# A change to a kernel

A Trainium2 kernel in raw Bass for eight cores. Each change is traced through the code before it is run; then its result is given, and at the end why.

## The inputs

The reference program's inputs, by name, type and shape, before any split over the cores:

~~~text
x: float32 [64, 256, 256]
ctx_1024: float32 [64, 120, 256]
mask_BxSxS2_bf1: bool [64, 256, 120]
g_xattn: float32 [1]
g_ffn: float32 [1]
L0_xattn_Wk: float32 [256, 256]
L0_xattn_bk: float32 [256]
L0_xattn_Wq: float32 [256, 256]
L0_xattn_bq: float32 [256]
L0_xattn_Wv: float32 [256, 256]
L0_xattn_bv: float32 [256]
L0_xattn_Wo: float32 [256, 256]
L0_xattn_bo: float32 [256]
L0_ffn_w_router: float32 [256, 16]
L0_ffn_w_fc: float32 [16, 256, 128]
L0_ffn_w_gate: float32 [16, 256, 128]
L0_ffn_w_proj: float32 [16, 128, 256]
~~~

## The kernel

This version passes the check below. Parts that the changes do not touch are left out, as marked.

~~~python
from contextlib import ExitStack
import numpy as np
import concourse.bass as bass
from concourse import mybir
F32 = mybir.dt.float32
F32R = mybir.dt.float32r
BF16 = mybir.dt.bfloat16
U8 = mybir.dt.uint8
U32 = mybir.dt.uint32
ACT = mybir.ActivationFunctionType
ALU = mybir.AluOpType
AX = mybir.AxisListType.X
CORES = 8
ROWS = 64
B, T, C, S2, H = ROWS // CORES, 256, 256, 120, 16
P = 128
HD = C // H
TT = T // P
CC = C // P
E, K, HE = 16, 2, 128
CAP = K * T // E
GB = 4
GROUPS = B // GB
# ... lines 24 to 31 left out
QCH = SLOTS // P
EPC = P // CAP
LAST = B - 1
GATHERED = 5
COLLECTED = B - GATHERED
# ... lines 37 to 41 left out
        self.sem, self.names = sem, names
    def upto(self, name, n=0):
        return n * len(self.names) + self.names.index(name) + 1
def build(nc, x, ctx_in, mask, g_x, g_f, Wk, bk, Wq, bq, Wv, bv, Wo, bo, w_r, w_fc, w_gate, w_proj,
          c_ident, c_upper, c_causal, c_iota, c_first, c_shift, out):
    st = ExitStack()
    with st:
# ... lines 49 to 52 left out
        def steps(name, names):
            return Steps(sem(name), names.split())
        back_rows = sb("back_rows", [P, QCH * C])
        wo = back_rows[:, 0:CC * C].rearrange("p (c n) -> p c n", c=CC)
        wq, wkv = sb("wq", [P, 2, CC, C], F32R), sb("wkv", [P, 2, CC, 2 * C], F32R)
        wr = sb("wr", [P, CC, 2 * E])
        wg, wf = sb("wg", [P, E, CC, HE]), sb("wf", [P, E, CC, HE])
        wp = sb("wp", [P, E, C])
        biases = sb("biases", [P, QCH, C])
        bqb, bkb, bvb, bob = (biases[:, j] for j in range(QCH))
        tg_x, tg_f = sb("tg_x", [P, 1]), sb("tg_f", [P, 1])
# ... lines 64 to 67 left out
        causal, allow = (back_rows[:, CC * C + j * TT * S2:CC * C + (j + 1) * TT * S2].rearrange("p (t k) -> p t k", t=TT) for j in range(2))
# ... lines 69 to 71 left out
        xin = sb("xin", [P, 2, TT, C])
        in_rows = sb("in_rows", [P, QCH * C])
# ... lines 74 to 80 left out
        turn_rows = sb("turn_rows", [P, K, TT, C])
# ... lines 82 to 91 left out
        xb = sb("xb", [P, 2, TT, C])
        kf = in_rows[0:S2, 2 * CC * S2:2 * CC * S2 + C]
# ... lines 94 to 96 left out
        rows_qy = sb("rows_qy", [P, 2, TT, C])
# ... lines 98 to 106 left out
        x1 = sb("x1", [P, B, TT, C])
# ... lines 108 to 110 left out
        xn2 = sb("xn2", [P, GB, TT, C])
# ... lines 112 to 122 left out
        xh, xl = sb("xh", [P, GB, TT, C], F32R), sb("xl", [P, GB, TT, C], F32R)
        th = sb("th", [P, 2, 2, P])
        hid = sb("hid", [P, E, P])
        first_xnT = x1[:, LAST].rearrange("p t c -> p (t c)").rearrange("p (c t) -> p c t", c=CC)
# ... lines 127 to 132 left out
        comb = [by_expert(xn2[:, 2 * m:2 * m + 2].rearrange("p b t c -> p (b t c)")) for m in range(COLLECTED - 1)]
        comb.append(by_expert(biases[:, :, :].rearrange("p j c -> p (j c)")))
        kbd_rows = kbd_all[:, :]
        combT = ([qT[:, 0:QCH], qT[:, QCH:2 * QCH]],
# ... lines 137 to 141 left out
        staged_rows = sb("staged", [P, QCH, C])
        staged = (staged_rows[:, :, :], chunks(flat_rows(yu, 2)), biases[:, :, :], chunks(back_rows[:, :]))
        x2T_rows = (staged_rows[:, :, :].rearrange("p q c -> p (q c)"), hid[:, E // 2:E, :].rearrange("p e n -> p (e n)"))
        x2T = [half[:, s * CC * T:(s + 1) * CC * T].rearrange("p (c t) -> p c t", c=CC) for half in x2T_rows for s in range(2)]
        in_dram = [nc.dram_tensor(f"outputs{n}", [SLOTS, C], F32, kind="Internal").ap() for n in range(GATHERED)]
        gathered = [a[:, :, :, :] for a in (xin, rows_qy, xb, turn_rows)] + [in_rows[:, :].rearrange("p (k t c) -> p k t c", k=K, t=TT)]
        ps = {f: [st.enter_context(nc.psum_tensor(f"ps_{f}{j}", [P, 512], F32)) for j in range(2)]
              for f in ("in", "max", "score", "out")}
        score_banks = ps["score"] + ps["max"]
        masked = lambda b, u: b >= 1 and u >= 4
        rank_bank = (ps["in"][1], ps["score"][0])
        norm_bank = lambda b: ps["in"][0] if b < LAST else ps["out"][0]
        slot_banks = (ps["in"], ps["max"])
        hidden_banks = ps["score"] + ps["in"]
        collect_banks = ps["in"] + ps["score"][:1]
        ident_in, wk_in, wv_in, wq_in, bk_in, bq_in, bv_in = (sem(n) for n in "ident_in wk_in wv_in wq_in bk_in bq_in bv_in".split())
        causal_in, shift_in, gates_in, back_in, experts_in = (sem(n) for n in "causal_in shift_in gates_in back_in experts_in".split())
        x_in, c_in, m_in = ([sem(f"{n}{j}") for j in range(2)] for n in ("x_in", "c_in", "m_in"))
        staged_out, rows_in = ([sem(f"{n}{j}") for j in range(m)] for n, m in (("staged_out", STAGED), ("rows_in", ROWS_KEPT)))
        out_done = sem("out_done")
        dve_c = steps("dve_c", "idents tbo")
        act_c = steps("act_c", "k_hi q_hi v_hi gates shift")
        gps_c = steps("gps_c", "ones scales zeros k_lo q_lo v_lo")
        pe_first = steps("pe_first", "k v")
        gps_r = steps("gps_r", "cast allow maskneg")
        gps_a = steps("gps_a", "veps rstd")
        gps_x = steps("gps_x", "xb")
        gps_d = steps("gps_d", "veps rstd")
        dve_r = steps("dve_r", "any row")
# ... lines 171 to 174 left out
        gps_l = steps("gps_l", "cl")
# ... lines 176 to 187 left out
        dve_d = steps("dve_d", "rd0 rd1 y0 y1 x1 stats aggr xn2")
# ... lines 189 to 192 left out
        dve_t = steps("dve_t", "gm sub sc1 wm1 oh1 p2 m2 eq2 sc2 wm2 oh2 gs rk posd gr at slot sum idx w1 w2")
# ... lines 194 to 198 left out
        act_m = steps("act_m", "xe00 xe01 xe10 xe11 xe20 xe21 xe30 " + of_pairs("th"))
        pe_m = steps("pe_m", " ".join(f"ds{b}0 ds{b}1" for b in range(GB)) + " " + of_pairs("gf"))
        pe_o = steps("pe_o", "pj0 pj1")
        act_o = steps("act_o", "oe0 oe1")
        dve_g = steps("dve_g", "first fin")
        dve_x = steps("dve_x", "take")
        gps_m = steps("gps_m", "comb")
        pe_w = steps("pe_w", "cT0 cT1")
        act_w = steps("act_w", "cT0 cT1")
        dve_l = steps("dve_l", "wl0 wl1")
# ... lines 209 to 214 stand in the diff
                                        for m in range(3))
        IDENT = [(ident[:, :], c_ident)]
        KEYS = ((staged_k, by_row(Wk)), wk_in), ((bkb[:, :], bk.partition_broadcast(P)), bk_in)
        QUERIES = ((staged_q, by_row(Wq)), wq_in), ((bqb[:, :], bq.partition_broadcast(P)), bq_in)
        VALUES = ((staged_v, by_row(Wv)), wv_in), ((bvb[:, :], bv.partition_broadcast(P)), bv_in)
        CAUSAL = [(causal[:, :, :], c_causal)]
        SHIFT = [(staged_shift, c_shift)]
        GATES = [(tg_x[:, :], g_x.partition_broadcast(P)), (tg_f[:, :], g_f.partition_broadcast(P)),
                 (bob[:, :], bo.partition_broadcast(P)), (staged_upper, c_upper)]
        BACK = [(wo[:, :, :], by_row(Wo)), (wr[:, :, 0:E], by_row(w_r)),
# ... lines 225 to 232 left out
        def _(sp):
            def load(n):
                sp.dma_start(xin[:, n], x[n].rearrange("(t p) c -> p t c", p=P)).then_inc(x_in[n], 16)
                sp.dma_start(msk[:, n], mask[n].rearrange("(t p) k -> p t k", p=P)).then_inc(m_in[n], 16)
                sp.dma_start(cin[:, n], ctx_in[n]).then_inc(c_in[n], 16)
            def store(n):
                sp.wait_ge(dve_g.sem, dve_g.upto("fin", n))
                sp.dma_start(out[n].rearrange("(t p) c -> p t c", p=P), x1[:, n]).then_inc(out_done, 16)
            def table(entries, landed):
                for dst, src in entries:
                    sp.dma_start(dst, src).then_inc(landed, 16)
            sp.dma_start(xin[:, 0], x[0].rearrange("(t p) c -> p t c", p=P)).then_inc(x_in[0], 16)
            table(IDENT, ident_in)
            sp.dma_start(cin[:, 0], ctx_in[0]).then_inc(c_in[0], 16)
            for entry, landed in KEYS[:1] + QUERIES[:1] + KEYS[1:]:
                table([entry], landed)
            sp.dma_start(msk[:, 0], mask[0].rearrange("(t p) k -> p t k", p=P)).then_inc(m_in[0], 16)
# ... lines 250 to 253 left out
            table(GATES, gates_in)
            table(SHIFT, shift_in)
            table(BACK, back_in)
            for m, entry in enumerate(EXPERTS):
                if m % 3 == 0:
                    sp.wait_ge(act_a.sem, act_a.upto("khi", m // 3 + 1))
                    for landed in (x_in, m_in, c_in):
                        sp.wait_ge(landed[(m // 3) % 2], 16 * (m // 6 + 2))
                table([entry], experts_in)
            for n in range(GATHERED):
                sp.wait_ge(act_o.sem, act_o.upto("oe1", n))
# ... lines 265 to 271 stand in the diff
                s = b % 2
                gp.wait_ge(m_in[s], 16 * (b // 2 + 1))
                if b >= 1:
                    gp.wait_ge(dve_r.sem, dve_r.upto("any", b - 1))
                    gp.wait_ge(gps_r.sem, gps_r.upto("maskneg", b - 1))
                nc.gpsimd.tensor_tensor(held_gp[:, :], epst[:, :], power[:, :], ALU.mult)
                nc.gpsimd.tensor_copy(allow[:, :, :], msk[:, s]).then_inc(gps_r.sem, 1)
                gp.wait_ge(gps_r.sem, gps_r.upto("cast", b))
                nc.gpsimd.tensor_tensor(allow[:, :, :], allow[:, :, :], causal[:, :, :], ALU.mult).then_inc(gps_r.sem, 1)
            def mask_rows(b):
                s = b % 2
                gp.wait_ge(dve_r.sem, dve_r.upto("any", b))
                if b >= 2:
                    gp.wait_ge(pe_b.sem, pe_b.upto("shT1", b - 2))
# ... lines 286 to 290 left out
            def scale_in(b):
                gp.wait_ge(dve_n.sem, dve_n.upto("aggr", b))
                nc.gpsimd.tensor_tensor(veps[:, :], mv[:, :, 1], epst[:, :], ALU.add).then_inc(gps_a.sem, 1)
                gp.wait_ge(gps_a.sem, gps_a.upto("veps", b))
                nc.gpsimd.tensor_tensor(rstd[:, :], veps[:, :], power[:, :], ALU.pow).then_inc(gps_a.sem, 1)
            def low_context(b):
                gp.wait_ge(act_l.sem, act_l.upto("cT", b - 1))
                nc.gpsimd.tensor_tensor(cT[:, 1], cin[:, b % 2], cT[:, 0], ALU.subtract).then_inc(gps_l.sem, 1)
            def with_bias(b):
                s = b % 2
                gp.wait_ge(x_in[s], 16 * (b // 2 + 1))
                if b >= 2:
                    gp.wait_ge(dve_d.sem, dve_d.upto("x1", b - 2))
                nc.gpsimd.tensor_tensor(xb[:, s], xin[:, s], bob[:, :].unsqueeze(1).broadcast_to([P, TT, C]),
                                        ALU.add).then_inc(gps_x.sem, 1)
            def scale_out(b):
                gp.wait_ge(dve_d.sem, dve_d.upto("aggr", b))
                nc.gpsimd.tensor_tensor(veps2[:, :], mv2[:, :, 1], epst[:, :], ALU.add).then_inc(gps_d.sem, 1)
                gp.wait_ge(gps_d.sem, gps_d.upto("veps", b))
                nc.gpsimd.tensor_tensor(rstd2[:, :], veps2[:, :], power[:, :], ALU.pow).then_inc(gps_d.sem, 1)
            def low_half(b):
                gp.wait_ge(act_h.sem, act_h.upto("xh", b))
                nc.gpsimd.tensor_tensor(xl[:, b % GB], xn2[:, b % GB], xh[:, b % GB], ALU.subtract).then_inc(gps_h.sem, 1)
            def weigh(m):
                gp.wait_ge(dve_x.sem, dve_x.upto("take", m))
                for t in range(TT):
                    ins = nc.gpsimd.tensor_tensor(comb[m][:, t], comb[m][:, t], pk[:, t, GB - COLLECTED + m, :].unsqueeze(2)
                                                  .broadcast_to([P, E, CAP]), ALU.mult)
                ins.then_inc(gps_m.sem, 1)
            def gather(n):
                g, b, rows = n // GB, n % GB, gathered[n % ROWS_KEPT]
                gp.wait_ge(dve_t.sem, dve_t.upto("idx", g))
                gp.wait_ge(staged_out[n % STAGED], 16 * (n // STAGED + 1))
                if n >= ROWS_KEPT:
                    gp.wait_ge(dve_g.sem, dve_g.upto("fin", n - ROWS_KEPT))
                for t in range(TT):
                    for k in range(K):
                        nc.gpsimd.indirect_dma_start(rows[:, k, t, :], None, in_dram[n][:, :], bass.IndirectOffsetOnAxis(
                            ap=idx[:, g, t, k, b:b + 1], axis=0)).then_inc(rows_in[n % ROWS_KEPT], 16)
            def step(b):
                prev, nxt, nxt2 = b >= 1, b + 1 < B, b + 2 < B
                if nxt2 and b != 1:
                    allowed(b + 2)
                if prev:
                    scale_out(b - 1)
                if nxt2 and b == 1:
                    allowed(b + 2)
# ... lines 338 to 350 stand in the diff
            gp.wait_ge(gps_c.sem, gps_c.upto("scales"))
            nc.gpsimd.memset(vext[:, :, :, HD + 1:2 * HD], 0.0)
            nc.gpsimd.memset(vext[:, :, :, HD:HD + 1], 1.0)
            nc.gpsimd.memset(wr[:, :, E:2 * E], 0.0)
            nc.gpsimd.memset(kbd_all[:, :].bitcast(F32), 0.0).then_inc(gps_c.sem, 1)
            scale_in(0)
            gp.wait_ge(causal_in, 16 * len(CAUSAL))
            allowed(0)
            mask_rows(0)
            gp.wait_ge(act_c.sem, act_c.upto("q_hi"))
            gp.wait_ge(dve_a.sem, dve_a.upto("qlo1", 0))
            nc.gpsimd.tensor_tensor(wkv[:, 1, :, 0:C], staged_k, wkv[:, 0, :, 0:C], ALU.subtract).then_inc(gps_c.sem, 1)
            nc.gpsimd.tensor_tensor(wq[:, 1], staged_q, wq[:, 0], ALU.subtract).then_inc(gps_c.sem, 1)
            scale_in(1)
            gp.wait_ge(act_c.sem, act_c.upto("v_hi"))
            gp.wait_ge(dve_a.sem, dve_a.upto("xn", 1))
            nc.gpsimd.tensor_tensor(wkv[:, 1, :, C:2 * C], staged_v, wkv[:, 0, :, C:2 * C], ALU.subtract).then_inc(gps_c.sem, 1)
            low_context(1)
            allowed(1)
            mask_rows(1)
            gp.wait_ge(dve_c.sem, dve_c.upto("tbo"))
            with_bias(0)
            for b in range(B + 1):
                step(b)
# ... lines 375 to 383 stand in the diff
            weigh(2)
            gp.wait_ge(pe_m.sem, pe_m.upto("gf7", GROUPS - 1))
            gather(3)
            gp.wait_ge(pe_o.sem, pe_o.upto("pj1", GATHERED + 1))
            gather(GB)
        @block.scalar
        def _(act):
            def load(n):
                s, b = n % 2, n - 2
                act.wait_ge(gps_x.sem, gps_x.upto("xb", b))
                act.dma_start(xin[:, s], x[n].rearrange("(t p) c -> p t c", p=P)).then_inc(x_in[s], 16)
# ... lines 395 to 398 left out
                else:
                    act.wait_ge(gps_l.sem, gps_l.upto("cl", b - 1))
                act.dma_start(cin[:, s], ctx_in[n]).then_inc(c_in[s], 16)
            def store(m):
                act.wait_ge(dve_f.sem, dve_f.upto("fin", m))
                n = GATHERED + m
                act.dma_start(out[n].rearrange("(t p) c -> p t c", p=P), x1[:, n]).then_inc(out_done, 16)
# ... lines 406 to 441 left out
            def turn_k(b):
                act.wait_ge(pe_a.sem, pe_a.upto("kTa", b))
                blk = ps["score"][0][:, 0:4 * S2].rearrange("p (g k) -> p g k", g=4)
# ... lines 445 to 467 left out
            def high_half(b):
                act.wait_ge(dve_d.sem, dve_d.upto("xn2", b))
                if b >= GB:
                    act.wait_ge(pe_m.sem, pe_m.upto(f"ds{GB - 1}{CC - 1}", 0))
                nc.scalar.copy(xh[:, b % GB], xn2[:, b % GB]).then_inc(act_h.sem, 1)
# ... lines 473 to 477 left out
            def gates(g):
                for u in range(E // 2):
# ... lines 480 to 484 left out
                    if g == 0 and u == 1:
                        norm_turned(LAST)
# ... lines 487 to 492 left out
                    if g == 1 and u == 5:
                        weights_turned(0)
            def weights_turned(m):
                for f in range(2):
                    act.wait_ge(pe_w.sem, pe_w.upto(f"cT{f}", m))
                    nc.scalar.copy(combT[m][0][:, 2 * f:2 * f + 2, :], ps["max"][f][:, :]
                                   .rearrange("p (q t) -> p q t", q=2)).then_inc(act_w.sem, 1)
# ... lines 500 to 507 left out
            def step(b):
                prev, cur, nxt = b >= 1, b < B, b + 1 < B
                if nxt:
# ... lines 511 to 514 left out
                if b + 2 < B:
# ... lines 516 to 520 left out
                if nxt:
# ... lines 522 to 529 left out
                if nxt:
# ... lines 531 to 540 left out
                if nxt:
# ... lines 542 to 546 left out
                if nxt:
# ... lines 548 to 550 left out
                if nxt:
                    turn_q(b + 1, 1)
                if b + 2 < B:
# ... lines 554 to 561 left out
            nc.scalar.copy(wkv[:, 0, :, 0:C], staged_k).then_inc(act_c.sem, 1)
# ... lines 563 to 570 left out
            nc.scalar.copy(wkv[:, 0, :, C:2 * C], staged_v).then_inc(act_c.sem, 1)
            split_context(1)
            act.wait_ge(gates_in, 16 * len(GATES))
            nc.scalar.activation(tg_x[:, :], tg_x[:, :], ACT.Tanh)
            nc.scalar.activation(tg_f[:, :], tg_f[:, :], ACT.Tanh).then_inc(act_c.sem, 1)
            for b in range(B + 1):
                step(b)
            gates(0)
            for n in range(GB - 1):
                outputs(n)
            for b in range(GB):
                slots_filled(1, b)
            outputs(GB - 1)
            gates(1)
# ... lines 585 to 595 stand in the diff
            heads = lambda a: a.rearrange("p (h d) -> p h d", h=H)
            def moments(b, src, st_, mv_, done):
                for t in range(TT):
                    ins = V.bn_stats(st_[:, t, :], src[:, t, :])
                ins.then_inc(done.sem, 1)
                dve.wait_ge(done.sem, done.upto("stats", b))
                V.memset(held[:, :], 0.0)
                for t in range(TT):
                    ins = V.bn_aggr(mv_[:, t, :], st_[:, t, :])
                ins.then_inc(done.sem, 1)
            def normed(src, mv_, rs_, dst):
                for t in range(TT):
                    ins = V.tensor_scalar(dst[:, t, :], src[:, t, :], mv_[:, t, 0:1], rs_[:, t:t + 1],
                                          ALU.subtract, ALU.mult)
# ... lines 610 to 619 left out
            def rows(b):
# ... lines 621 to 626 left out
                V.tensor_scalar(qscale[:, s], anyk[:, s], HD ** -0.5, None, ALU.mult).then_inc(dve_r.sem, 1)
            def maxima(b, units):
                s = b % 2
                for u in units:
                    t, quad = divmod(u, 4)
                    dve.wait_ge(pe_b.sem, pe_b.upto(f"max{u}", b))
                    V.tensor_reduce(shiftq[:, s, t, quad // 2, 4 * (quad % 2):4 * (quad % 2) + 4],
                                    score_banks[u % 4][:, 0:4 * SP2].rearrange("p (h k) -> p h k", h=4),
                                    AX, ALU.max).then_inc(dve_b.sem, 1)
# ... lines 636 to 639 left out
            def bias_k(b):
# ... lines 641 to 646 left out
                V.tensor_tensor(kf[:, :], bank[0:S2, 0:C], bkb[0:S2, :], ALU.add).then_inc(dve_a.sem, 1)
            def bias_v(b):
# ... lines 649 to 652 left out
                V.tensor_tensor(vext[:, b % 2, :, 0:HD], heads(bank[0:S2, C:2 * C]), heads(bvb[0:S2, :]),
                                ALU.add).then_inc(dve_v.sem, 1)
# ... lines 655 to 658 left out
            def bias_q(b):
# ... lines 660 to 662 left out
                V.tensor_tensor(qf[:, :, :], ps["in"][1][:, :].rearrange("p (t c) -> p t c", t=TT),
                                bqb[:, :].unsqueeze(1).broadcast_to([P, TT, C]), ALU.add).then_inc(dve_a.sem, 1)
            def split_q(b):
# ... lines 666 to 668 left out
                V.tensor_scalar(qcat[:, 1, :, 0:4:2, :], heads(qf[:, 1, :]).unsqueeze(2).broadcast_to([P, H, 2, HD]),
                                scale, None, ALU.mult).then_inc(dve_a.sem, 1)
                for t in range(TT):
# ... lines 672 to 675 left out
                    for r in (1, 3):
                        ins = V.scalar_tensor_tensor(qcat[:, t, :, r, :], heads(qf[:, t, :]), qscale[:, b % 2, t:t + 1],
                                                     qcat[:, t, :, 0, :], ALU.mult, ALU.subtract)
                    ins.then_inc(dve_a.sem, 1)
            def turn_k(b):
                dve.wait_ge(pe_a.sem, pe_a.upto("kTb", b))
                blk = ps["score"][1][:, 0:4 * S2].rearrange("p (g k) -> p g k", g=4)
                V.tensor_copy(kbd[0:QK, 8:16:2, 0:S2], blk[0:QK])
                V.tensor_copy(kbd[QK:P, 9:16:2, 0:S2], blk[QK:P]).then_inc(dve_k.sem, 1)
            def heads_normed(b):
                yh = [bank[:, :].rearrange("p (h d) -> p h d", h=H) for bank in ps["out"]]
                for t in range(TT):
                    dve.wait_ge(pe_d.sem, pe_d.upto(f"yn{t}", b))
                    V.reciprocal(rden[:, t, :], yh[t][:, :, HD]).then_inc(dve_d.sem, 1)
                for t in range(TT):
                    dve.wait_ge(dve_d.sem, dve_d.upto(f"rd{t}", b))
                    V.tensor_tensor(heads(y[:, t, :]), yh[t][:, :, 0:HD],
                                    rden[:, t, :].unsqueeze(2).broadcast_to([P, H, HD]), ALU.mult).then_inc(dve_d.sem, 1)
            def residual(b):
                dve.wait_ge(pe_d.sem, pe_d.upto("wo", b))
                dve.wait_ge(gps_x.sem, gps_x.upto("xb", b))
                V.scalar_tensor_tensor(x1[:, b], ps["out"][1][:, :].rearrange("p (t c) -> p t c", t=TT), tg_x[:, 0:1],
                                       xb[:, b % 2], ALU.mult, ALU.add).then_inc(dve_d.sem, 1)
                dve.wait_ge(dve_d.sem, dve_d.upto("x1", b))
                moments(b, x1[:, b], stat2, mv2, dve_d)
            def norm_again(b):
                dve.wait_ge(dve_d.sem, dve_d.upto("aggr", b))
# ... lines 703 to 705 left out
                normed(x1[:, b], mv2, rstd2, xn2[:, b % GB]).then_inc(dve_d.sem, 1)
# ... lines 707 to 714 left out
            def choose_first(g):
# ... lines 716 to 720 left out
                V.scalar_tensor_tensor(rows_of(eq[:, :, :, :]), rows_of(glog[:, g]), 0.0, early, ALU.is_equal,
                                       ALU.mult).then_inc(dve_t.sem, 1)
# ... lines 723 to 726 left out
            def choose_second(g):
                dve.wait_ge(dve_t.sem, dve_t.upto("oh1", g))
                dve.wait_ge(act_t.sem, act_t.upto("gex", g))
                V.scalar_tensor_tensor(tiles_of(p2[:, :, :, :]), tiles_of(oh[:, :, 0]), -2.0, tiles_of(prob[:, :, :, :]),
                                       ALU.mult, ALU.add).then_inc(dve_t.sem, 1)
# ... lines 732 to 736 left out
                V.tensor_tensor(rows_of(eq[:, :, :, :]), rows_of(eq[:, :, :, :]), early, ALU.mult).then_inc(dve_t.sem, 1)
# ... lines 738 to 741 left out
                V.tensor_reduce(gs[:, :, :], prob[:, :, :, :], AX, ALU.add).then_inc(dve_t.sem, 1)
            def positions(g):
                dve.wait_ge(pe_t.sem, pe_t.upto("rk", g))
                flat = lambda a: a.rearrange("p t k b e -> p (t k b e)")
                V.tensor_tensor(flat(rk[:, :, :, :, :]), flat(oh[:, :, :, :, :]), rank_bank[g][:, 0:TT * K * GB * E],
                                ALU.mult).then_inc(dve_t.sem, 1)
                dve.wait_ge(dve_t.sem, dve_t.upto("rk", g))
                V.tensor_tensor(posd[:, :, :, :], rk[:, :, 0], rk[:, :, 1], ALU.add).then_inc(dve_t.sem, 1)
# ... lines 750 to 754 left out
            def indices(g):
                rows = lambda a: a.rearrange("p t k b e -> p (t k b) e")
                V.tensor_tensor(rows(at[:, :, :, :, :]), rows(oh[:, :, :, :, :]),
                                base[:, :].unsqueeze(1).broadcast_to([P, TT * K * GB, E]), ALU.mult).then_inc(dve_t.sem, 1)
                flat = lambda a: a.rearrange("p t k b e -> p (t k b e)")
                dve.wait_ge(dve_t.sem, dve_t.upto("at", g))
                V.scalar_tensor_tensor(flat(at[:, :, :, :, :]), flat(rk[:, :, :, :, :]), float(CAP), flat(at[:, :, :, :, :]),
                                       ALU.min, ALU.add).then_inc(dve_t.sem, 1)
                dve.wait_ge(dve_t.sem, dve_t.upto("slot", g))
                V.tensor_reduce(isum[:, :, :, :].rearrange("p t k b -> p (t k b)"), rows(at[:, :, :, :, :]), AX,
                                ALU.add).then_inc(dve_t.sem, 1)
                dve.wait_ge(dve_t.sem, dve_t.upto("sum", g))
                V.tensor_copy(idx[:, g], isum[:, :, :, :]).then_inc(dve_t.sem, 1)
                V.tensor_scalar(wk[:, g, :, 0], gr[:, :, :], tg_f[:, 0:1], None, ALU.mult).then_inc(dve_t.sem, 1)
                V.scalar_tensor_tensor(wk[:, g, :, 1], gr[:, :, :], tg_f[:, 0:1], m2[:, :, :], ALU.mult,
                                       ALU.mult).then_inc(dve_t.sem, 1)
            def weights():
                g = GROUPS - 1
                V.tensor_tensor(ohs[:, :, :, :], oh[:, :, 0], oh[:, :, 1], ALU.add).then_inc(dve_w.sem, 1)
                V.tensor_tensor(prob[:, :, :, :], prob[:, :, :, :], per_e(gr), ALU.mult).then_inc(dve_w.sem, 1)
                dve.wait_ge(dve_w.sem, dve_w.upto("prob"))
                V.tensor_tensor(pk[:, :, :, :], prob[:, :, :, :], ohs[:, :, :, :], ALU.mult).then_inc(dve_w.sem, 1)
                V.tensor_scalar(posc[:, :, :, :], posd[:, :, :, :], float(CAP), None, ALU.min).then_inc(dve_w.sem, 1)
            slot = iota[:, :].unsqueeze(1).broadcast_to([P, E, CAP])
            def dispatch(g, b):
                if b >= 2:
                    dve.wait_ge(pe_m.sem, pe_m.upto(f"ds{b - 2}1", g))
                elif g == 0:
                    for t in range(TT):
                        dve.wait_ge(pe_a.sem, pe_a.upto(f"qT{t}b", LAST))
# ... lines 785 to 789 left out
            def taken(m):
                dve.wait_ge(dve_w.sem, dve_w.upto("posc"))
                if m == COLLECTED - 1:
                    dve.wait_ge(staged_out[2], 16)
                dve.wait_ge(gps_h.sem, gps_h.upto("xl", LAST))
                for t in range(TT):
                    ins = V.tensor_tensor(comb[m][:, t], slot, posc[:, t, GB - COLLECTED + m, :].unsqueeze(2)
                                          .broadcast_to([P, E, CAP]), ALU.is_equal)
                ins.then_inc(dve_x.sem, 1)
# ... lines 799 to 803 left out
            def hidden(g, u):
# ... lines 805 to 807 left out
                V.scalar_tensor_tensor(th[:, u % 2], th[:, u % 2], 1.0, gate, ALU.add, ALU.mult).then_inc(dve_m.sem, 1)
                dve.wait_ge(dve_m.sem, dve_m.upto(f"ga{u}", g))
                V.scalar_tensor_tensor(hid[:, 2 * u:2 * u + 2, :], th[:, u % 2], 0.5, lin,
                                       ALU.mult, ALU.mult).then_inc(dve_m.sem, 1)
            def low_weights(m):
                for f in range(2):
                    dve.wait_ge(act_w.sem, act_w.upto(f"cT{f}", m))
                    hi, lo = (half[:, 2 * f:2 * f + 2, :] for half in combT[m])
# ... lines 816 to 823 left out
            def add_rows(n):
                rows = gathered[n % ROWS_KEPT]
                dve.wait_ge(rows_in[n % ROWS_KEPT], 16 * TT * K * (n // ROWS_KEPT + 1))
                for k in range(K):
                    if k:
                        dve.wait_ge(dve_g.sem, dve_g.upto("first", n))
                    for t in range(TT):
                        ins = V.scalar_tensor_tensor(x1[:, n, t, :], rows[:, k, t, :], wk[:, n // GB, t, k, n % GB:n % GB + 1],
                                                     x1[:, n, t, :], ALU.mult, ALU.add)
                    ins.then_inc(dve_g.sem, 1)
            def final(m):
                n = GATHERED + m
# ... lines 836 to 841 stand in the diff
            def gated_bias():
                dve.wait_ge(gates_in, 16 * len(GATES))
                V.tensor_copy(upper[:, :], staged_upper)
                dve.wait_ge(act_c.sem, act_c.upto("gates"))
                V.tensor_scalar(bob[:, :], bob[:, :], tg_x[:, 0:1], None, ALU.mult).then_inc(dve_c.sem, 1)
            def step(b):
                prev, cur, nxt, nxt2 = b >= 1, b < B, b + 1 < B, b + 2 < B
                if cur:
                    maxima(b, (0, 1))
                if nxt:
                    low_inputs(b + 1)
# ... lines 853 to 855 left out
                if cur:
                    maxima(b, (2, 3))
# ... lines 858 to 861 left out
                if nxt:
                    bias_k(b + 1)
                    bias_v(b + 1)
                if cur:
                    maxima(b, (4, 5))
                    maxima(b, (6, 7))
                if nxt:
# ... lines 869 to 871 left out
                if nxt:
                    bias_q(b + 1)
                if nxt2:
# ... lines 875 to 877 left out
                if nxt:
                    split_q(b + 1)
                if nxt2:
                    moments_in(b + 2)
                if b == LAST:
# ... lines 883 to 885 left out
                if nxt:
# ... lines 887 to 889 left out
                if nxt2:
# ... lines 891 to 902 left out
            V.tensor_scalar(bigident[:, :], ident[:, :], BIG, None, ALU.mult).then_inc(dve_c.sem, 1)
# ... lines 904 to 912 left out
            for b in range(B):
                step(b)
            step(B)
# ... lines 916 to 918 left out
            residual(LAST)
            norm_again(LAST)
            for u in range(E // 2):
                hidden(0, u)
                if u == 0:
                    sums(0)
                    indices(0)
                if u == 3:
                    logits(GROUPS - 1)
                    choose_first(1)
            choose_second(1)
            positions(1)
            for b in range(GB):
                dispatch(1, b)
                if b == 1:
# ... lines 934 to 947 stand in the diff
            low_weights(1)
            low_outputs(0)
            add_rows(1)
# ... lines 951 to 962 stand in the diff
            def project_first(w, m):
                for c in range(CC):
                    ins = mm(ps["out"][m][0:S2, m * C:(m + 1) * C], cin[:, 0, c, :], w[:, c, :], start=c == 0, stop=c == CC - 1)
                return ins
            def turn_inputs(b):
                in0 = ps["in"][0]
                if b == 0:
                    pe.wait_ge(c_in[0], 16)
                    pe.wait_ge(wk_in, 16)
                    project_first(staged_k, 0).then_inc(pe_first.sem, 1)
                    pe.wait_ge(ident_in, 16 * len(IDENT))
# ... lines 974 to 980 left out
            def keep_warm(n):
                for _ in range(n):
                    mm(ps["max"][0][:, :].rearrange("p (a b) -> p a b", b=P), ones[:, :],
                       ones[:, :].unsqueeze(1).broadcast_to([P, 4, P]), start=True, stop=True)
            THREE = ((0, 0), (1, 0), (0, 1))
            def project_kv(b):
                pe.wait_ge(gps_l.sem, gps_l.upto("cl", b - 1))
                pe.wait_ge(dve_a.sem, dve_a.upto("xl", b))
                pairs = [(c, x, w) for x, w in THREE for c in range(CC)]
                for n, (c, x, w) in enumerate(pairs):
                    ins = mm(ps["in"][0][0:S2, :], cT[:, x, c, :], wkv[:, w, c, :], start=n == 0, stop=n == len(pairs) - 1)
                ins.then_inc(pe_a.sem, 1)
            def project_q(b, t):
                pe.wait_ge(dve_a.sem, dve_a.upto("xl", b))
                pairs = [(c, x, w) for x, w in THREE for c in range(CC)]
                for n, (c, x, w) in enumerate(pairs):
                    ins = mm(ps["in"][1][:, t * C:(t + 1) * C], xnT[:, x, c, t * P:(t + 1) * P], wq[:, w, c, :],
# ... lines 998 to 1001 left out
            def turn_k(b):
                pe.wait_ge(dve_a.sem, dve_a.upto("klo", b))
                for f in range(2):
                    if b >= 1:
                        pe.wait_ge(act_s.sem, act_s.upto(f"e{4 + f}", b - 1))
                    for g in range(4):
                        ins = tr(ps["score"][f][:, g * S2:(g + 1) * S2].bitcast(F32R),
# ... lines 1009 to 1023 left out
            def maxima(b, units):
                s = b % 2
                pe.wait_ge(gps_r.sem, gps_r.upto("maskneg", b))
                pe.wait_ge(dve_k.sem, dve_k.upto("kTb", b))
                for u in units:
                    t, quad = divmod(u, 4)
                    bank = score_banks[u % 4]
                    if quad == 0:
                        pe.wait_ge(act_a.sem, act_a.upto(f"qT{t}b", b))
                    if masked(b, u):
                        pe.wait_ge(act_f.sem, act_f.upto(f"mask{u}", b - 1))
                    elif u >= 4:
                        pe.wait_ge(dve_b.sem, dve_b.upto(f"max{u - 4}", b))
                    elif u < 2:
                        pe.wait_ge(act_a.sem, act_a.upto("kTa", b))
                    elif b >= 1:
                        pe.wait_ge(act_s.sem, act_s.upto(f"e{u + 4}", b - 1))
                    if not masked(b, u):
                        mm(bank[:, 0:4 * SP2].rearrange("p (h k) -> p h k", h=4), bigident[:, :],
                           maskneg[:, s, t, :].unsqueeze(1).broadcast_to([P, 4, SP2]), start=True, stop=False)
                    for p in range(2):
                        g = 2 * quad + p
                        ins = mm(bank[:, p * 2 * SP2:(p + 1) * 2 * SP2], qT[:, g, t * P:(t + 1) * P],
                                 kbd[:, HP * g:HP * (g + 1), :].rearrange("p h k -> p (h k)"), start=False, stop=p == 1,
                                 skip_group_check=masked(b, u))
                    ins.then_inc(pe_b.sem, 1)
# ... lines 1050 to 1055 left out
            def scores(b, units):
                for u in units:
# ... lines 1058 to 1064 left out
                    for p in range(2):
                        h = 2 * u + p
                        dst = bank[0:S2, p * T:(p + 1) * T]
                        mm(dst, kbd[:, h, 0:S2], qT[:, u, :], start=True, stop=False)
                        ins = mm(dst, shift[:, h % MH, :], shiftT[:, h // MH, :], start=False, stop=True)
                    ins.then_inc(pe_s.sem, 1)
            def values(b, f):
                for g in (2 * f, 2 * f + 1):
                    bank = ps["out"][f]
                    if g == 2 and b >= 1:
                        pe.wait_ge(dve_d.sem, dve_d.upto("x1", b - 1))
# ... lines 1076 to 1078 left out
                    for j in range(4):
                        ins = mm(bank[32 * j:32 * (j + 1), (g % 2) * T:(g % 2 + 1) * T], vext[:, b % 2, 4 * g + j, :],
# ... lines 1081 to 1089 left out
            def turn_heads(b):
                pe.wait_ge(dve_d.sem, dve_d.upto("y1", b))
# ... lines 1092 to 1095 left out
            def attend(b):
                pe.wait_ge(act_d.sem, act_d.upto("yT", b))
                for t in range(TT):
                    for c in range(CC):
                        ins = mm(ps["out"][1][:, t * C:(t + 1) * C], yT[:, c, t * P:(t + 1) * P], wo[:, c, :],
                                 start=c == 0, stop=c == CC - 1)
                ins.then_inc(pe_d.sem, 1)
            def turn_normed(b):
                pe.wait_ge(dve_d.sem, dve_d.upto("xn2", b))
                if b + 2 < B:
                    pe.wait_ge(dve_v.sem, dve_v.upto("v", b + 2))
                for c in range(CC):
                    for t in range(TT):
                        ins = tr(norm_bank(b)[:, c * T + t * P:c * T + (t + 1) * P], xn2[:, b % GB, t, c * P:(c + 1) * P],
                                 ident[:, :])
                ins.then_inc(pe_d.sem, 1)
            def logits(g):
                pe.wait_ge(act_d.sem, act_d.upto("x2T", g * GB + GB - 1))
                for c in range(CC):
                    for b in range(GB):
                        ins = mm(ps["out"][1][2 * E * b:2 * E * (b + 1), 0:T], wr[:, c, :], x2T[b][:, c, :],
# ... lines 1117 to 1123 left out
            def rank(g):
                pe.wait_ge(dve_t.sem, dve_t.upto("oh2", g))
                if g == 0:
                    pe.wait_ge(act_a.sem, act_a.upto("qT1b", LAST))
                else:
                    pe.wait_ge(dve_m.sem, dve_m.upto("hid4", g - 1))
                for t in range(TT):
                    for k in range(K):
                        dst = rank_bank[g][:, (t * K + k) * GB * E:(t * K + k + 1) * GB * E]
                        upto = [(upper, t, k)] + [(ones, v, k) for v in range(t)] + [(ones, v, 0) for v in range(TT) if k]
                        for n, (tri, v, c) in enumerate(upto):
                            ins = mm(dst, tri[:, :], oh[:, v, c].rearrange("p b e -> p (b e)"), start=n == 0,
                                     stop=n == len(upto) - 1)
                ins.then_inc(pe_t.sem, 1)
            def dispatch(g, b):
                pe.wait_ge(gps_h.sem, gps_h.upto("xl", g * GB + b))
                for t in range(TT):
                    pe.wait_ge(dve_p.sem, dve_p.upto(f"disp{b}{t}", g))
                    for c in range(CC):
                        if t == 0:
                            if b >= 2:
                                pe.wait_ge(act_m.sem, act_m.upto(f"xe{b - 2}{c}", g))
                            elif g == 0 and b == 0:
                                pe.wait_ge(act_a.sem, act_a.upto(f"qT1{'ab'[c]}", LAST))
                                pe.wait_ge(act_d.sem, act_d.upto("x2T", LAST - 1))
                            elif g == 0:
                                pe.wait_ge(act_s.sem, act_s.upto(f"e{6 + c}", LAST))
# ... lines 1151 to 1156 left out
                        for n, half in enumerate((xh, xl)):
                            ins = mm(slot_banks[b % 2][c][:, :], half[:, b, t, c * P:(c + 1) * P],
# ... lines 1159 to 1162 left out
            def hidden(g, u):
# ... lines 1164 to 1169 left out
                for p in range(2):
                    for m, w in enumerate((wg, wf)):
                        for c in range(CC):
                            ins = mm(hidden_banks[u % 4][:, (2 * p + m) * P:(2 * p + m + 1) * P], w[:, 2 * u + p, c, :],
                                     xe[:, c, 2 * u + p, :], start=c == 0, stop=c == CC - 1)
                ins.then_inc(pe_m.sem, 1)
            def turn_weights(m):
                pe.wait_ge(gps_m.sem, gps_m.upto("comb", m))
                for f in range(2):
                    if m:
                        pe.wait_ge(dve_l.sem, dve_l.upto(f"wl{f}", m - 1))
                    for q in range(2):
                        for t in range(TT):
                            ins = tr(ps["max"][f][:, q * T + t * P:q * T + (t + 1) * P],
                                     comb[m][:, t].rearrange("p e s -> p (e s)")[:, (2 * f + q) * P:(2 * f + q + 1) * P],
                                     ident[:, :])
                    ins.then_inc(pe_w.sem, 1)
            def outputs(n):
                g, b = n // GB, n % GB
                for f in range(2):
# ... lines 1190 to 1194 left out
                        pe.wait_ge(act_o.sem, act_o.upto(f"oe{f}", n - 1))
                    if n > GATHERED:
                        pe.wait_ge(dve_o.sem, dve_o.upto(f"ol{f}", n - 1 - GATHERED))
                    for e in range(8 * f, 8 * f + 8):
                        j, q = e % EPC, e // EPC
                        ins = mm(ps["out"][f][j * CAP:(j + 1) * CAP, (q % 2) * C:(q % 2 + 1) * C],
                                 hid[:, e, b * CAP:(b + 1) * CAP], wp[:, e, :], start=True, stop=True)
                    ins.then_inc(pe_o.sem, 1)
            def collect(m):
                pe.wait_ge(dve_l.sem, dve_l.upto("wl1", m))
                pe.wait_ge(dve_o.sem, dve_o.upto("ol1", m))
                pairs = [(q, w, o) for w, o in THREE for q in range(QCH)]
                for t in range(TT):
# ... lines 1208 to 1227 stand in the diff
                    project_kv(b + 1)
                maxima(b, (4, 5))
                if prev:
                    turn_heads(b - 1)
                if nxt:
                    project_q(b + 1, 0)
                maxima(b, (6, 7))
                if prev:
                    attend(b - 1)
                shifts(b)
                if nxt:
# ... lines 1239 to 1242 left out
                if nxt:
# ... lines 1244 to 1249 left out
                if nxt:
                    turn_q(b + 1, 0)
                values(b, 1)
                if nxt:
# ... lines 1254 to 1260 left out
            for t in range(TT):
                for c in range(CC):
                    ins = mm(ps["in"][1][:, t * C:(t + 1) * C], first_xnT[:, c, t * P:(t + 1) * P], staged_q[:, c, :],
# ... lines 1264 to 1269 left out
            for b in range(B):
                step(b)
            dispatch(0, 0)
            heads_turned(LAST)
            dispatch(0, 1)
            turn_heads(LAST)
            dispatch(0, 2)
            dispatch(0, 3)
            attend(LAST)
            for u in range(E // 2):
                hidden(0, u)
                if u == 1:
                    turn_normed(LAST)
                if u == 2:
                    logits(GROUPS - 1)
                if u == 3:
# ... lines 1286 to 1292 stand in the diff
            outputs(GB - 1)
            for u in range(E // 2):
                hidden(1, u)
                if u == 5:
                    turn_weights(0)
# ... lines 1298 to 1305 stand in the diff
            collect(2)
_INS = ["x", "ctx_1024", "mask_BxSxS2_bf1", "g_xattn", "g_ffn", "L0_xattn_Wk", "L0_xattn_bk", "L0_xattn_Wq",
        "L0_xattn_bq", "L0_xattn_Wv", "L0_xattn_bv", "L0_xattn_Wo", "L0_xattn_bo", "L0_ffn_w_router",
        "L0_ffn_w_fc", "L0_ffn_w_gate", "L0_ffn_w_proj"]
_BY_BATCH = ("x", "ctx_1024", "mask_BxSxS2_bf1")
def _constants():
    n = np.arange(P)
    shift = np.zeros((P, MH, S2), np.float32)
    for j in range(MH):
        shift[j, j, :] = -1.0
        shift[MH + np.arange(S2), j, np.arange(S2)] = BIG
# ... lines 1317 to 1325 left out
def kernel(**inputs):
# ... lines 1327 to 1336 left out
    per_core = [{**{n: a[B * c:B * (c + 1)] for n, a in split.items()}, **shared} for c in range(CORES)]
    args = [nc.dram_tensor(n, per_core[0][n].shape, mybir.dt.from_np(per_core[0][n].dtype), kind="ExternalInput").ap()
            for n in [f"in_{name}" for name in _INS] + list(_constants())]
    out = nc.dram_tensor("out", (B, T, C), F32, kind="ExternalOutput").ap()
# ... lines 1341 to 1343 left out
~~~

## The check

Each version is built for the chip and then run in the instruction-level simulator with its race detector on. The run must end, and the outputs must be finite and agree with the reference within bounds. A version can fail by a data race, a semaphore race, a deadlock, NaN or inf, wrong values, a read of memory that it has not written, or a refusal by the build. The simulator fills memory that was never written with NaN and refuses most reads of bytes that still belong to an earlier tile. The race detector takes semaphore waits and drains, with what follows from them, as order. Queue order serves between TensorE's matmuls and transposes, except in the row-tile case below; on another engine it does not order a compute instruction's write after an earlier compute instruction's read, whatever the distance. It also counts as data races, when nothing orders them, two engines on one PSUM bank and 32-partition quadrant, reads included; two matmuls from different row tiles of one tiling mode into one bank and quadrant; and two Pool instructions in which different Q7 cores both read or both write the same 16 partitions, the cores being counted from each operand's start partition. A wait on an engine's compute instruction covers its earlier compute instructions. Most reads of SBUF or PSUM bytes last written under another tensor's name are refused, padding included.

## Change 1, to the kernel above

~~~diff
--- before.py
+++ after.py
@@ -209,6 +209,7 @@
         dve_o = steps("dve_o", "ol0 ol1")
         pe_c = steps("pe_c", "cl")
         dve_f = steps("dve_f", "fin")
+        pe_z, dve_z = steps("pe_z", "cl0 cl1"), steps("dve_z", "fin0 fin1")
         by_row = lambda w: w.rearrange("(c p) n -> p c n", p=P)
         staged_shift, staged_upper = work[:, 0:MH * S2], work[:, 1024:1024 + P]
         staged_k, staged_v, staged_q = (work[:, (4 + m) * CC * C:(5 + m) * CC * C].rearrange("p (c n) -> p c n", c=CC)
@@ -265,7 +266,7 @@
                 sp.dma_start(in_dram[n].rearrange("(q p) c -> p q c", p=P), staged[n % STAGED]).then_inc(staged_out[n % STAGED], 16)
             for n in range(GATHERED):
                 store(n)
-            sp.wait_ge(out_done, 16 * B)
+            sp.wait_ge(out_done, 16 * (B + 1))
         @block.gpsimd
         def _(gp):
             def allowed(b):
@@ -338,13 +339,18 @@
                 if nxt2:
                     scale_in(b + 2)
                     gp.wait_ge(dve_a.sem, dve_a.upto("xn", b + 2))
+                if b == GB + 1:
+                    gp.wait_ge(dve_t.sem, dve_t.upto("oh1", 0))
+                if nxt and not nxt2:
+                    gp.wait_ge(dve_d.sem, dve_d.upto("xn2", b - 1))
                 if nxt:
                     with_bias(b + 1)
+                if nxt2:
+                    low_context(b + 2)
                 if 2 <= b < GB + 2:
                     low_half(b - 2)
                 if nxt2:
                     mask_rows(b + 2)
-                    low_context(b + 2)
             nc.gpsimd.memset(ones[:, :], 1.0).then_inc(gps_c.sem, 1)
             nc.gpsimd.memset(power[:, :], -0.5)
             nc.gpsimd.memset(epst[:, :], EPS).then_inc(gps_c.sem, 1)
@@ -375,9 +381,9 @@
             for b in range(GB, B):
                 low_half(b)
             gather(0)
-            weigh(0)
             gp.wait_ge(pe_m.sem, pe_m.upto(f"ds{GB - 1}{CC - 1}", GROUPS - 1))
             gather(1)
+            weigh(0)
             weigh(1)
             gp.wait_ge(pe_m.sem, pe_m.upto("gf3", GROUPS - 1))
             gather(2)
@@ -585,11 +591,14 @@
             outputs(GB)
             weights_turned(1)
             outputs(GATHERED)
+            weights_turned(2)
             outputs(GATHERED + 1)
-            weights_turned(2)
             outputs(GATHERED + 2)
-            for m in range(COLLECTED):
+            for m in range(COLLECTED - 1):
                 store(m)
+            for t in range(TT):
+                act.wait_ge(dve_z.sem, dve_z.upto(f"fin{t}"))
+                act.dma_start(out[LAST].rearrange("(t p) c -> p t c", p=P)[:, t, :], x1[:, LAST, t, :]).then_inc(out_done, 16)
         @block.vector
         def _(dve):
             V = nc.vector
@@ -836,6 +845,11 @@
                 dve.wait_ge(pe_c.sem, pe_c.upto("cl", m))
                 V.scalar_tensor_tensor(x1[:, n], collect_banks[m][:, :].rearrange("p (t c) -> p t c", t=TT),
                                        tg_f[:, 0:1], x1[:, n], ALU.mult, ALU.add).then_inc(dve_f.sem, 1)
+            def last_final():
+                for t in range(TT):
+                    dve.wait_ge(pe_z.sem, pe_z.upto(f"cl{t}"))
+                    V.scalar_tensor_tensor(x1[:, LAST, t, :], collect_banks[COLLECTED - 1][:, t * C:(t + 1) * C], tg_f[:, 0:1],
+                                           x1[:, LAST, t, :], ALU.mult, ALU.add).then_inc(dve_z.sem, 1)
             def tables():
                 dve.wait_ge(back_in, 16 * len(BACK))
                 V.tensor_scalar(base[:, :], first[:, :], -float(CAP), float(E * CAP - 1), ALU.mult, ALU.add)
@@ -934,14 +948,15 @@
                     sums(1)
                     indices(1)
                     weights()
-                if b >= 2:
-                    taken(b - 2)
             slots_filled(1)
+            taken(0)
             for u in range(E // 2):
                 hidden(1, u)
                 if u == 1:
+                    taken(1)
+                if u == 3:
                     taken(2)
-                if u == 3:
+                if u == 4:
                     add_rows(0)
                 if u == 6:
                     low_weights(0)
@@ -951,12 +966,12 @@
             low_outputs(1)
             low_weights(2)
             add_rows(2)
+            add_rows(3)
             low_outputs(2)
             final(0)
-            add_rows(3)
+            add_rows(GB)
             final(1)
-            add_rows(GB)
-            final(2)
+            last_final()
         @block.tensor
         def _(pe):
             mm, tr = nc.tensor.matmul, nc.tensor.transpose
@@ -1208,20 +1223,26 @@
                     for n, (q, w, o) in enumerate(pairs):
                         ins = mm(collect_banks[m][:, t * C:(t + 1) * C], combT[m][w][:, q, t * P:(t + 1) * P],
                                  oe[m][o][:, q, :], start=n == 0, stop=n == len(pairs) - 1)
-                ins.then_inc(pe_c.sem, 1)
+                    if m == COLLECTED - 1:
+                        ins.then_inc(pe_z.sem, 1)
+                if m < COLLECTED - 1:
+                    ins.then_inc(pe_c.sem, 1)
             def step(b):
                 prev, nxt = b >= 1, b + 1 < B
                 maxima(b, (0, 1))
                 if b == 0:
                     pe.wait_ge(wv_in, 16)
                     project_first(staged_v, 1).then_inc(pe_first.sem, 1)
-                if b == LAST:
-                    rank(0)
                 if nxt:
                     turn_inputs(b + 1)
+                else:
+                    maxima(b, (2, 3))
                 if prev:
                     heads_turned(b - 1)
-                maxima(b, (2, 3))
+                if nxt:
+                    maxima(b, (2, 3))
+                else:
+                    rank(0)
                 if b == 0:
                     pe.wait_ge(gps_c.sem, gps_c.upto("v_lo"))
                 if nxt:
@@ -1286,7 +1307,7 @@
                     turn_logits(GROUPS - 1)
             for n in range(GB - 1):
                 outputs(n)
-                if n == 0:
+                if n == 1:
                     rank(1)
             for b in range(GB):
                 dispatch(1, b)
@@ -1298,8 +1319,8 @@
             outputs(GB)
             turn_weights(1)
             outputs(GATHERED)
+            turn_weights(2)
             outputs(GATHERED + 1)
-            turn_weights(2)
             collect(0)
             outputs(GATHERED + 2)
             collect(1)
~~~

### Trace

1. The diff, hunk by hunk.
 - Semaphores `pe_z` (cl0, cl1) and `dve_z` (fin0, fin1) are added.
 - SP's last wait on `out_done` goes from 16·B to 16·(B+1).
 - Pool `step`: two waits are added before `with_bias` (`oh1` at b = 5, `xn2` at b = 6), and `low_context(b + 2)` moves ahead of `low_half` and `mask_rows`.
 - Pool tail: `weigh(0)` moves behind `gather(1)`.
 - Scalar tail: `weights_turned(2)` moves ahead of `outputs(6)`; the store of row block 7 becomes two DMAs on `dve_z`.
 - Vector: `last_final` is added, working on halves of `collect_banks[2]` and `x1[:, 7, t]`.
 - Vector tail: the `taken` calls move to after `slots_filled(1)` and to u = 1 and u = 3; `add_rows(0)` moves to u = 4.
 - Vector end: `add_rows(3)` and `add_rows(4)` move earlier, and `final(2)` becomes `last_final()`.
 - Tensor: `collect(2)` increments `pe_z` after each t.
 - Tensor `step`: at b = 7, `maxima(2,3)` goes before `heads_turned(6)` and `rank(0)` after it.
 - Tensor tail: `rank(1)` moves behind `outputs(1)`, and `turn_weights(2)` ahead of `outputs(6)`.

2. Do the store counts agree? SP stores n = 0 to 4, five DMAs. Scalar's `store(m)` for m = 0 and 1 covers n = 5 and 6. The new loop issues two more for row block 7. That is 5 + 2 + 2 = 9 DMAs at 16 each, 144, and 16·(8+1) = 144. The count agrees.

3. Can the new Pool waits close a cycle? At b = 6 Pool waits for `xn2` of block 5. That needs `rstd2` of block 5, which `scale_out(5)` produces at the top of the same Pool step, and `xb` of block 5, which step 4's `with_bias(5)` produced. The inputs for block 7 were issued in Pool step 5 (`low_context(7)`, `scale_in(7)`). Printed producers therefore lie ahead of the wait. At b = 5 the wait for `oh1` of group 0 rests on `choose_first(0)`, whose call line is left out. No printed line makes it depend on `with_bias(6)`, and no cycle is shown.

4. Does the earlier `low_context` lose an order? It waits for `cT` of the preceding block from Scalar, exactly as before; its own wait travels with it. It is separated only from `low_half` and `mask_rows`, which write other names. This closes.

5. Do the moved `weigh` and `taken` calls stall? `taken(0)` on Vector needs `posc` from `weights()`, traced before it, and `xl` of block 7. Pool waits for `ds31` of group 1, runs `gather(1)`, then `weigh(0)` on `take` 0. Tensor's `turn_weights(0)` at u = 5 waits for `comb` 0. Vector reaches `taken(0)` after `slots_filled(1)`, before `hidden(1, 0)`, so it is not held by u = 5. Pool then does `weigh(1)` (take 1, Vector u = 1), waits for gf3, does `gather(2)`, and `weigh(2)` needs take 2, issued at Vector u = 3. Vector's `taken(2)` waits for `staged_out[2]` at 16, an SP store of output block 2, long issued. No circular wait.

6. Does the new tail order of Tensor, Scalar and Vector run? Tensor: outputs(5), turn_weights(2), outputs(6), collect(0), outputs(7), collect(1), collect(2). `turn_weights(2)` waits for `wl0` and `wl1` of m = 1, and Vector's `low_weights(1)` stands before `low_outputs(0)`. Scalar does `weights_turned(1)`, outputs(5), `weights_turned(2)`, outputs(6). `outputs(6)` on Tensor needs `ol` of 0, given by `low_outputs(0)`. `outputs(7)` needs `ol` of 1, and `low_outputs(1)` precedes `low_weights(2)`. `add_rows(3)` needs `gather(3)`, held only for gf7. `add_rows(4)` needs `gather(4)`, held for `pj1` of block 6 and `fin` of block 0, from `add_rows(0)` at u = 4. The order completes.

7. Does Tensor's block-7 step still issue `maxima(2,3)` once? With b = 7, `nxt` is false, so the first `else` runs it and the second branch runs `rank(0)` instead. With b below 7 only the second runs it. It is called once either way. `rank(0)` goes into `ps["in"][1]` behind its printed waits; the lines of `heads_turned` are left out, so that bank relation cannot be followed further.

8. Are `last_final`'s operands legal? `V.scalar_tensor_tensor` has one PSUM tensor input, a half bank of 256 fp32, plus `x1[:, 7, t, :]` in SBUF and the pointer scalar `tg_f`. The Trainium skill's PSUM page allows one PSUM tensor input to a Vector instruction. The output is SBUF. Legal.

9. Which bank does `collect(2)` write, and when does Vector read it? `collect_banks = ps["in"] + ps["score"][:1]`, so index 2 is `ps["score"][0]`, declared `[P, 512]` F32: 2048 bytes per partition, one whole bank. With C = 256, t = 0 fills columns 0 to 255 and t = 1 fills columns 256 to 511 of that same bank, on all 128 partitions, four quadrants.
 - `pairs` holds three products by QCH, which is at least 3 matmuls per t. QCH's value rests on a left-out line, but each t certainly issues matmuls.
 - After the last matmul of t = 0, `ins.then_inc(pe_z.sem, 1)` brings `pe_z` to 1. Tensor goes straight on to t = 1; the loop body has no wait.
 - Vector at t = 0 waits for `pe_z.upto("cl0")` = 0·2 + 0 + 1 = 1, then reads `collect_banks[2][:, 0:256]`.

10. Does anything order that Vector read against the t = 1 matmuls? Tensor's waits in `collect` (`wl1`, `ol1`) stand before the t loop, so none makes t = 1 wait for `fin0`. Vector's wait is only for cl0, and its wait for cl1 = 2 comes after the first read has been issued. Is `fin0` waited on anywhere by Tensor? `dve_z` is waited on only by Scalar's two DMAs. The read and the t = 1 writes are therefore unordered.

11. Would disjoint columns save it? The Trainium skill's PSUM page states that a TensorE write and a VectorE access to the same bank and 32-partition quadrant collide even at disjoint columns, and should be guarded by bank. The check likewise counts two engines on one bank and quadrant as a data race. Before the change, `final(2)` waited for `cl`, attached after both halves, so the read followed every write. The change removes exactly that order. The lines of the t loop are all printed, so no unseen wait can stand there.

12. Weighing: the counts, the waits of the moved calls and the operand forms close. The half-bank handoff does not: on every schedule the Vector read of half 0 is unordered with the matmuls of half 1 in `ps["score"][0]`. No printed line suggests an earlier deadlock, stale read or refusal. The forecast is a data race by PSUM bank conflict in `collect(2)` against `last_final`.

Verdict before the run: it fails with a data race (chance of passing: 4 in 100).

### Result

The version failed with a data race.

~~~text
PsumBankConflict: PSUM bank conflict (core 0): DVE READ(ps_score0) and the earlier PE WRITE(ps_score0) both use PSUM bank 4, partitions 0-31, and nothing orders them: the earlier instruction is PE instruction #1578 and engine DVE is only synchronized with PE instructions through #1566.
Prior Instruction I-4078 :  PE Matmult out=[dt.float32@ps_score0_set+256:[[512, 128], [1, 256]]] in=[dt.float32r@xl_set+1792:[[2048, 128], [1, 256]], dt.float32r@xh_set+896:[[2048, 128], [1, 128]]] start_tensor_calc=False stop_tensor_calc=True tile_size=(128, 128) tile_position=(0, 0)  update:S[pe_z]++1
Current Instruction I-1993 : DVE TensorScalarPtr wait:S[pe_z]>=1 out=[dt.float32@x1_set+3584:[[4096, 128], [1, 256]]] in=[dt.float32@ps_score0_set:[[512, 128], [1, 256]], dt.float32@tg_f_set:[[1, 128], [1, 1]], dt.float32@x1_set+3584:[[4096, 128], [1, 256]]] op0=AluOpType.mult reverse0=False op1=AluOpType.add reverse1=False apply_transpose=False is_tensor_scalar_addr=False is_scalar_tensor_tensor=True is_tensor_tensor_scan=False negate_second_output=False  update:S[dve_z]++1
~~~

## Trying a fix

Steps 9 and 10 found it: PE #1578 is half 1's last matmul (`ps_score0_set+256`), #1566, twelve earlier, half 0's, which raised `pe_z` to 1. Each half needs its own bank; `ps["score"][1]`, last used by `hidden(1, 5)`, preserves the overlap that waiting for `cl1` would lose.

~~~diff
--- before.py
+++ after.py
@@ -155,4 +155,5 @@
         hidden_banks = ps["score"] + ps["in"]
         collect_banks = ps["in"] + ps["score"][:1]
+        collect_bank = lambda m, t: ps["score"][t] if m == COLLECTED - 1 else collect_banks[m]
         ident_in, wk_in, wv_in, wq_in, bk_in, bq_in, bv_in = (sem(n) for n in "ident_in wk_in wv_in wq_in bk_in bq_in bv_in".split())
         causal_in, shift_in, gates_in, back_in, experts_in = (sem(n) for n in "causal_in shift_in gates_in back_in experts_in".split())
@@ -849,5 +850,5 @@
                 for t in range(TT):
                     dve.wait_ge(pe_z.sem, pe_z.upto(f"cl{t}"))
-                    V.scalar_tensor_tensor(x1[:, LAST, t, :], collect_banks[COLLECTED - 1][:, t * C:(t + 1) * C], tg_f[:, 0:1],
+                    V.scalar_tensor_tensor(x1[:, LAST, t, :], collect_bank(COLLECTED - 1, t)[:, t * C:(t + 1) * C], tg_f[:, 0:1],
                                            x1[:, LAST, t, :], ALU.mult, ALU.add).then_inc(dve_z.sem, 1)
             def tables():
@@ -1222,5 +1223,5 @@
                 for t in range(TT):
                     for n, (q, w, o) in enumerate(pairs):
-                        ins = mm(collect_banks[m][:, t * C:(t + 1) * C], combT[m][w][:, q, t * P:(t + 1) * P],
+                        ins = mm(collect_bank(m, t)[:, t * C:(t + 1) * C], combT[m][w][:, q, t * P:(t + 1) * P],
                                  oe[m][o][:, q, :], start=n == 0, stop=n == len(pairs) - 1)
                     if m == COLLECTED - 1:
~~~

Vector reads half 0 in `score[0]` while Tensor fills half 1 in `score[1]`, and reads that only after `cl1`. The new risk is an earlier reader of `score[1]`: Vector's `hidden(1, 5)` precedes `low_weights(2)`, whose `wl1` Tensor awaits, and Scalar's read likely precedes Vector's through a left-out wait. No count or allocation changes. Only the split stores run later, so a hidden second fault is unlikely. Chance of passing: 91 in 100.

The patched version passed the check.

The run confirms the two-bank handoff in the simulator's check; the patched version was not run on a chip. The patch cures the fault and gives up nothing. That Scalar's earlier read of `ps["score"][1]` is ordered was a guess at left-out lines, marked "likely". The printed lines give an order of their own: Scalar's `weights_turned(2)` stands behind `gates(1)`, Vector's `low_weights(2)` waits for its `cT` counts, and Tensor's `collect(2)` waits for `wl1`. The forecast's "Only the split stores run later" is false: Vector's second half also follows the reported read. No run tested the other hunks alone.

## Why change 1 failed

The deciding rule, in the check and on the Trainium skill's PSUM page, is that two engines need an order per bank and quadrant, not per address. Before the change, `final(2)` waited for `cl`, attached after both halves, so the read followed every write to the bank.

A chip would be exposed too: the PSUM page reports a collision error and wrong read data for a matmul write beside a Vector read in one bank, disjoint columns included. This kernel on a chip: not run.

The trace in hindsight. The forecast was right, and steps 9 to 11 decided it. Three side remarks do not hold, and none touches the forecast. Step 4 calls the `cT` that `low_context` waits for that of the preceding block. It is the same block's: the line subtracts `cT[:, 0]` from that block's own `cin`, and the count starts at block 1 because block 0 is projected straight from `cin`, so `b - 1` is the index of block b. Step 6 has `gather(4)` held for `fin` of block 0. That wait exists only if `ROWS_KEPT` is at most 4; its value is left out, and `gathered` lists five buffers, which speaks for 5 and no such wait. Step 6 also has `gather(3)` held only for gf7. It waits for `idx` of group 0 and for `staged_out` as well, and it stands behind `weigh(2)`, which waits for take 2; none of these closes a cycle.

Step 9's "at least 3 matmuls per t" leaned on a left-out line, though the number can be formed from the print: the four biases taken by `range(QCH)` give QCH = 4, so 12 per t, as the message bears out. Step 3 rested on the unprinted call of `choose_first(0)`, and step 7 left `heads_turned` open.

The patched version keeps the Pool waits, the moved `weigh` and `taken` calls and the `rank` moves, which settles those doubts for the check.

To carry over. When one semaphore step after a whole PSUM tile is split into one step per part, check whether the parts share a bank and quadrants. If they do, and the reader is on another engine, something must still order the early read against the later part's matmuls, even at disjoint columns.
